# A change to a kernel

A Trainium2 kernel in Tile for eight cores. Each change is traced through the code before it is run; then its result is given, and at the end why.

## The inputs

From the reference program:

~~~python
kernel_name = 'mk_seq_postln_d1_jaxref_r8_1f2560'
_drawn_inputs = setup_float32
def setup_float32(seed: int=0):
    np.random.seed(seed)
    _w = jnp.asarray
    def _L0_attn_setup():
        import jax, jax.numpy as jnp
        import numpy as np
        import math
        NUM_HEADS = 16
        key = jax.random.key(0)
        ks = jax.random.split(key, 5)
        B, S, D = (2, 256, 256)
        scale = 1.0 / math.sqrt(D)
        return {'x': jax.random.normal(ks[0], (B, S, D), dtype=jnp.float32), 'Wq': jax.random.normal(ks[1], (D, D), dtype=jnp.float32) * scale, 'Wk': jax.random.normal(ks[2], (D, D), dtype=jnp.float32) * scale, 'Wv': jax.random.normal(ks[3], (D, D), dtype=jnp.float32) * scale, 'Wp': jax.random.normal(ks[4], (D, D), dtype=jnp.float32) * scale}
    _L0_attn_in = _L0_attn_setup()
    def _L0_ffn_setup():
        import jax, jax.numpy as jnp
        import numpy as np
        H, I, E, K = (256, 96, 8, 2)
        NUM_LOADED = 8
        key = jax.random.key(0)
        ks = jax.random.split(key, 5)
        scale = 0.02
        return {'hidden_states': jax.random.normal(ks[0], (2, 128, H), dtype=jnp.float32), 'router_w': jax.random.normal(ks[1], (E, H), dtype=jnp.float32) * scale, 'gate_w': jax.random.normal(ks[2], (E, I, H), dtype=jnp.float32) * scale, 'up_w': jax.random.normal(ks[3], (E, I, H), dtype=jnp.float32) * scale, 'down_w': jax.random.normal(ks[4], (E, H, I), dtype=jnp.float32) * scale}
    _L0_ffn_in = _L0_ffn_setup()
    _d = {'L0_attn_x': _L0_attn_in['x'], 'L0_attn_Wq': _L0_attn_in['Wq'], 'L0_attn_Wk': _L0_attn_in['Wk'], 'L0_attn_Wv': _L0_attn_in['Wv'], 'L0_attn_Wp': _L0_attn_in['Wp'], 'L0_ffn_router_w': _L0_ffn_in['router_w'], 'L0_ffn_gate_w': _L0_ffn_in['gate_w'], 'L0_ffn_up_w': _L0_ffn_in['up_w'], 'L0_ffn_down_w': _L0_ffn_in['down_w']}
    _x0 = _d['L0_attn_x']
    _d['L0_attn_x'] = jax.random.normal(jax.random.fold_in(jax.random.key(0), 1), (2, 512, 256), dtype=_x0.dtype)
    del _x0
    return _d
def setup_float32(seed=0):
    import zlib
    import numpy as np
    out = dict(_drawn_inputs(seed))
    spreads = {}
    factors = {'L0_ffn_router_w': 8.0,
     'L0_ffn_gate_w': 7.777,
     'L0_ffn_up_w': 7.713,
     'L0_ffn_down_w': 7.692}
    for name, (base, spread) in spreads.items():
        noise = np.random.default_rng([zlib.crc32(name.encode()), seed]).standard_normal(out[name].shape)
        drawn = base * np.exp(spread * noise) if base else spread * noise
        out[name] = jnp.asarray(drawn.astype(out[name].dtype))
    for name, factor in factors.items():
        out[name] = (out[name] * factor).astype(out[name].dtype)
    return out
def setup_inputs():
    return {k: jnp.asarray(v).astype(jnp.bfloat16) for k, v in setup_float32(0).items()}
~~~

## The kernel

This version passes the check below. Lines that stand in the diff are not repeated here, as marked.

~~~python
import concourse.bass as bass
import concourse.tile as tile
from concourse import mybir
from concourse.libnrt import (
    PhysicalAddress,
    get_dma_mask_from_physical,
    logical_to_physical_core_id,
)
# ... lines 9 to 38 stand in the diff
                base = arm.logical - rank
                node = arm.node_id_4
                def addr(r):
                    return PhysicalAddress.from_phys(
                        logical_to_physical_core_id(base + r, node), node_id=node
                    )
                dst = addr(0)
                if rank != 0:
                    m = get_dma_mask_from_physical(arm.pa.phys, dst.phys)
                    cc.remote_dma(
                        every[:, rank, :],
                        y[:],
                        remote_sem=recv,
                        pid=dst.pnc,
                        routing_id=dst.rid,
                        dma_engine_mask=m,
                    )
                else:
                    cc.wait_entry_barrier(synchronizes=[every[:]])
                    n = sum(
                        get_dma_mask_from_physical(addr(r).phys, dst.phys).bit_count()
                        for r in range(1, 8)
                    )
                    cc.wait_inc(recv, n, acquire=[every[:]])
        o0 = out[0, :, :].rearrange("(i j) d -> i j d", j=4)
        o1 = out[1, :, :].rearrange("(i j) d -> i j d", j=4)
# ... lines 65 to 357 stand in the diff
~~~

## The check

Each version is built for the chip and then run in the instruction-level simulator with its race detector on. The run must end, and the outputs must be finite and agree with the reference within bounds. A version can fail by a data race, a semaphore race, a deadlock, NaN or inf, wrong values, a read of memory that it has not written, or a refusal by the build. The simulator fills memory that was never written with NaN and refuses most reads of bytes that still belong to an earlier tile. Tile gives a tile its slot at its first write; tiles of one tag take their slots in the order in which the code first writes them, while other ready work may be reordered; a deadlock over slots is found when the kernel is built.

## Change 1, to the kernel above

~~~diff
--- before.py
+++ after.py
@@ -9,30 +9,32 @@
 BF = mybir.dt.bfloat16
 HF = mybir.dt.float16
 F32 = mybir.dt.float32
+I32 = mybir.dt.int32
+U32 = mybir.dt.uint32
 ALU = mybir.AluOpType
 ACTF = mybir.ActivationFunctionType
+AX = mybir.AxisListType
 EPS = 1e-5
+NEG = -1e30
+SE = (256 * EPS) ** 0.5
+ZLO, ZHI = 1e-30, 1e30
+WARM = 44
 def input_shard_spec():
     return {"L0_attn_x": ("core_a", None, None)}
 def kernel(tc, ins, outs):
     nc = tc.nc
     out = outs[0]
-    x = ins["L0_attn_x"]
-    wq, wk, wv, wp = (ins["L0_attn_W" + c] for c in "qkvp")
-    rw = ins["L0_ffn_router_w"]
-    gw, uw, dw = ins["L0_ffn_gate_w"], ins["L0_ffn_up_w"], ins["L0_ffn_down_w"]
     group = [list(range(8))]
     with (
         tc.sbuf_pool(name="c", bufs=1) as cp,
-        tc.psum_pool(name="ps", bufs=5) as pS,
+        tc.psum_pool(name="ps", bufs=4) as pS,
         tc.psum_pool(name="pt", bufs=2) as pT,
         tc.psum_pool(name="po", bufs=1) as pO,
     ):
         every = cp.tile([128, 8, 256], BF, name="every")
         y = cp.tile([128, 256], BF, name="y")
-        nc.gpsimd.memset(every[:].bitcast(mybir.dt.uint32), 0)
         with tc.collective(replica_groups=group, shared_outs=[every[:]], sems=1) as cc:
-            _body(nc, tc, cp, pS, pT, pO, x, wq, wk, wv, wp, rw, gw, uw, dw, y)
+            Layer(tc, cp, pS, pT, pO, ins, y).run()
             (recv,) = cc.sems
             for arm in tc.SwitchCoreId([mybir.EngineType.Pool]):
                 rank = arm.logical % 8
@@ -65,293 +67,448 @@
         nc.sync.dma_start(out=o0[:, 0, :], in_=y[:])
         nc.scalar.dma_start(out=o1, in_=every[:, 4:8, :])
         nc.sync.dma_start(out=o0[:, 1:4, :], in_=every[:, 1:4, :])
-def _body(nc, tc, cp, pS, pT, pO, x, wq, wk, wv, wp, rw, gw, uw, dw, y):
-    V, A, G, T, SP = nc.vector, nc.scalar, nc.gpsimd, nc.tensor, nc.sync
-    def sb(shape, dt, name):
-        return cp.tile(shape, dt, name=name)
-    xs = sb([128, 4, 256], BF, "xs")
-    SP.dma_start(out=xs[:], in_=x[0, :, :].rearrange("(p j) d -> p j d", j=4))
-    wn = {}
-    for k, w, e in (("k", wk, A), ("q", wq, SP), ("v", wv, A), ("p", wp, SP)):
-        wn[k] = sb([128, 2, 256], BF, "w" + k)
-        e.dma_start(out=wn[k][:], in_=w[:, :].rearrange("(b p) d -> p b d", p=128))
-    gn = sb([128, 6, 256], BF, "gn")
-    un = sb([128, 6, 256], BF, "un")
-    dn = sb([128, 2, 768], BF, "dn")
-    rn = sb([8, 256], BF, "rn")
-    SP.dma_start(
-        out=gn[:], in_=gw[:, :, :].rearrange("e i d -> (e i) d").rearrange("(t p) d -> p t d", p=128)
-    )
-    SP.dma_start(
-        out=un[:], in_=uw[:, :, :].rearrange("e i d -> (e i) d").rearrange("(t p) d -> p t d", p=128)
-    )
-    for hb in range(2):
-        G.dma_start(
-            out=dn[:, hb, :].rearrange("p (e i) -> p e i", e=8),
-            in_=dw[:, hb * 128 : hb * 128 + 128, :].rearrange("e p i -> p e i"),
+def head_slot(s, c, r):
+    return s // 2, 4 * c + 2 * (s % 2) + r
+class Layer:
+    def __init__(self, tc, cp, pS, pT, pO, ins, y):
+        self.tc, self.nc = tc, tc.nc
+        self.cp, self.pS, self.pT, self.pO = cp, pS, pT, pO
+        self.ins, self.y = ins, y
+    def sb(self, shape, dt, name):
+        return self.cp.tile(shape, dt, name=name)
+    def s_bank(self, name, shape=(128, 512), dt=F32):
+        return self.pS.tile(list(shape), dt, name=name, tag="s")
+    def t_bank(self, name, shape=(128, 1024), dt=BF):
+        return self.pT.tile(list(shape), dt, name=name, tag="t")
+    def run(self):
+        self.load()
+        self.constants()
+        self.project()
+        self.early()
+        self.attention()
+        self.weights()
+        w2, r2, rz = self.rest(self.O, "m")
+        bad = self.check(rz)
+        nc = self.nc
+        flag = nc.values_load(
+            bad[0:1, 0:1],
+            engines=[
+                mybir.EngineType.PE,
+                mybir.EngineType.Activation,
+                mybir.EngineType.DVE,
+                mybir.EngineType.Pool,
+            ],
+            min_val=0,
+            max_val=1,
         )
-    G.dma_start(out=rn[:], in_=rw[:, :])
-    id32 = sb([128, 128], F32, "id32")
-    G.memset(id32[:], 0.0)
-    G.affine_select(
-        out=id32[:], in_=id32[:], compare_op=ALU.not_equal, fill=1.0, base=0,
-        pattern=[[-1, 128]], channel_multiplier=1,
-    )
-    idb = sb([128, 128], BF, "idb")
-    V.tensor_copy(idb[:], id32[:])
-    idh = sb([128, 128], HF, "idh")
-    V.tensor_copy(idh[:], id32[:])
-    cen = sb([128, 2, 256], BF, "cen")
-    G.memset(cen[:], -1.0 / 256)
-    for a in range(2):
-        V.tensor_scalar(
-            out=cen[:, a, a * 128 : a * 128 + 128], in0=id32[:], scalar1=-1.0 / 256, scalar2=None, op0=ALU.add
+        with self.tc.If(flag > 0, preferred_fallthrough_block=False):
+            O = self.attention_true_max()
+            w2b, r2b, _ = self.rest(O, "f")
+            nc.vector.tensor_copy(w2[:], w2b[:])
+            nc.vector.tensor_copy(r2[:], r2b[:])
+        nc.vector.tensor_scalar(out=self.y[:], in0=w2[:, 0:256], scalar1=r2[:], scalar2=None, op0=ALU.mult)
+    def load(self):
+        nc, sb, ins = self.nc, self.sb, self.ins
+        V, A, G, SP = nc.vector, nc.scalar, nc.gpsimd, nc.sync
+        x = ins["L0_attn_x"][0, :, :].rearrange("(p j) d -> p j d", j=4)
+        self.xs = [sb([128, 2, 256], BF, f"xs{i}") for i in range(2)]
+        SP.dma_start(out=self.xs[0][:], in_=x[:, 0:2, :])
+        A.dma_start(out=self.xs[1][:], in_=x[:, 2:4, :])
+        self.wn = {}
+        for k, e in (("k", SP), ("q", A), ("v", SP), ("p", SP)):
+            self.wn[k] = sb([128, 2, 256], BF, "w" + k)
+            e.dma_start(out=self.wn[k][:], in_=ins["L0_attn_W" + k][:, :].rearrange("(b p) d -> p b d", p=128))
+        self.gn = sb([128, 6, 256], BF, "gn")
+        self.un = sb([128, 6, 256], BF, "un")
+        self.dn = sb([128, 2, 768], BF, "dn")
+        self.rn = sb([8, 256], BF, "rn")
+        for t, k in ((self.gn, "gate"), (self.un, "up")):
+            SP.dma_start(
+                out=t[:],
+                in_=ins[f"L0_ffn_{k}_w"][:, :, :].rearrange("e i d -> (e i) d").rearrange("(t p) d -> p t d", p=128),
+            )
+    def constants(self):
+        nc, sb = self.nc, self.sb
+        V, A, G = nc.vector, nc.scalar, nc.gpsimd
+        idb = self.idb = sb([128, 128], BF, "idb")
+        G.memset(idb[:].bitcast(U32), 0)
+        G.affine_select(
+            out=idb[:], in_=idb[:], compare_op=ALU.not_equal, fill=1.0, base=0,
+            pattern=[[-1, 128]], channel_multiplier=1,
         )
-    M0 = sb([128, 32, 4], F32, "M0")
-    G.memset(M0[:], 1.0)
-    for jj in range(4):
-        sl = M0[32 * jj : 32 * jj + 32].rearrange("p a b -> p (a b)")
-        G.affine_select(
-            out=sl, in_=sl, compare_op=ALU.is_ge, fill=0.0, base=-jj, pattern=[[1, 128]], channel_multiplier=-4
+        G.dma_start(out=self.rn[:], in_=self.ins["L0_ffn_router_w"][:, :])
+        nm0 = sb([128, 32, 4], F32, "nm0")
+        G.memset(nm0[:], 0.0)
+        for jj in range(4):
+            sl = nm0[32 * jj : 32 * jj + 32].rearrange("p a b -> p (a b)")
+            G.affine_select(
+                out=sl, in_=sl, compare_op=ALU.is_ge, fill=NEG, base=-jj, pattern=[[1, 128]], channel_multiplier=-4
+            )
+        dw = self.ins["L0_ffn_down_w"]
+        for hb in range(2):
+            G.dma_start(
+                out=self.dn[:, hb, :].rearrange("p (e i) -> p e i", e=8),
+                in_=dw[:, hb * 128 : hb * 128 + 128, :].rearrange("e p i -> p e i"),
+            )
+        self.Vs = sb([128, 4, 16, 17], HF, "Vs")
+        G.memset(self.Vs[:, :, :, 16:17], 1.0)
+        self.PT = []
+        for kt in range(4):
+            self.PT.append(sb([128, 16, 128], BF, f"PT{kt}"))
+            if kt:
+                G.memset(self.PT[kt][:].bitcast(U32)[:, :, 0 : 16 * kt], 0)
+        self.one = sb([128, 1], F32, "one")
+        G.memset(self.one[:], 1.0)
+        self.ones = sb([1, 128], F32, "ones")
+        G.memset(self.ones[:], 1.0)
+        self.se = sb([1, 1], F32, "se")
+        G.memset(self.se[:], SE)
+        self.mh = sb([128, 1], F32, "mh")
+        G.memset(self.mh[:], -0.5)
+        idh = self.idh = sb([128, 128], HF, "idh")
+        V.tensor_copy(idh[:], idb[:])
+        cen = self.cen = sb([128, 2, 256], BF, "cen")
+        V.memset(cen[:], -1.0 / 256)
+        for a in range(2):
+            V.tensor_scalar(
+                out=cen[:, a, a * 128 : a * 128 + 128], in0=idb[:], scalar1=-1.0 / 256, scalar2=None, op0=ALU.add
+            )
+        pm = self.pm = sb([128, 2], F32, "pm")
+        V.reduce_sum(out=pm[:], in_=idb[:].rearrange("p (a r e) -> p r a e", r=2, e=16), axis=AX.XY)
+        self.jv = nc.vector.partition_id() % 4
+        nm = self.nm = sb([128, 32], BF, "nm")
+        V.tensor_copy(nm[:].unsqueeze(2), nm0[:, :, bass.ds(self.jv, 1)])
+        ab = self.ab = sb([128, 1], F32, "ab")
+    def project(self):
+        nc, sb, idb = self.nc, self.sb, self.idb
+        V, A, G, T = nc.vector, nc.scalar, nc.gpsimd, nc.tensor
+        self.O = [self.pO.tile([128, 512], F32, name=f"O{c}", tag=f"o{c}") for c in range(2)]
+        with self.tc.high_priority(offset=-100000):
+            for i in range(WARM):
+                T.matmul(self.O[1][:, 256:384], idb[:], idb[:], start=True, stop=True, skip_group_check=True)
+        xp = [self.t_bank(f"xp{c}", (128, 4, 128)) for c in range(2)]
+        for j in range(4):
+            for c in range(2):
+                T.transpose(xp[c][:, j, :], self.xs[j // 2][:, j % 2, c * 128 : c * 128 + 128], idb[:])
+        xT = [sb([128, 4, 4, 32], BF, f"xT{c}") for c in range(2)]
+        xq = self.xq = [sb([128, 4, 32], BF, f"xq{c}") for c in range(2)]
+        for c in range(2):
+            (A.copy if c else V.tensor_copy)(
+                xT[c][:].rearrange("p k j q -> p j k q"), xp[c][:].rearrange("p j (k q) -> p j k q", k=4)
+            )
+        for c in range(2):
+            V.tensor_copy(xq[c][:].unsqueeze(2), xT[c][:, :, bass.ds(self.jv, 1), :])
+        xTf = [t[:].rearrange("p k j q -> p (k j q)") for t in xT]
+        xqf = self.xqf = [t[:].rearrange("p k q -> p (k q)") for t in xq]
+        def wtrans(k, eng):
+            ps = self.s_bank("w" + k, (128, 2, 256), BF)
+            for db in range(2):
+                for eb in range(2):
+                    T.transpose(
+                        ps[:, db, eb * 128 : eb * 128 + 128], self.wn[k][:, eb, db * 128 : db * 128 + 128], idb[:]
+                    )
+            t = sb([128, 2, 256], BF, f"W{k}T")
+            eng(t[:], ps[:])
+            return t
+        WkT = wtrans("k", V.tensor_copy)
+        WqT = wtrans("q", A.copy)
+        K0, K1 = self.K0, self.K1 = sb([128, 2, 128], HF, "K0"), sb([128, 2, 384], HF, "K1")
+        ps = self.s_bank("k0", (128, 2, 128))
+        for c in range(2):
+            for db in range(2):
+                T.matmul(ps[:, c, :], WkT[:, db, c * 128 : c * 128 + 128], xTf[db][:, 0:128], start=db == 0, stop=db == 1)
+        A.copy(K0[:], ps[:])
+        Qb = self.Qb = sb([128, 2, 2, 128], HF, "Qb")
+        for par in range(2):
+            ps = self.s_bank(f"q{par}", (128, 2, 128))
+            for c in range(2):
+                for db in range(2):
+                    T.matmul(ps[:, c, :], WqT[:, db, c * 128 : c * 128 + 128], xqf[db], start=db == 0, stop=db == 1)
+            if par:
+                A.mul(Qb[:, :, par, :], ps[:], self.pm[:, par : par + 1])
+            else:
+                V.tensor_scalar(
+                    out=Qb[:, :, par, :], in0=ps[:], scalar1=self.pm[:, par : par + 1], scalar2=None, op0=ALU.mult
+                )
+        for c in range(2):
+            ps = self.t_bank(f"k1{c}", (128, 384), F32)
+            for db in range(2):
+                T.matmul(ps[:], WkT[:, db, c * 128 : c * 128 + 128], xTf[db][:, 128:512], start=db == 0, stop=db == 1)
+            V.tensor_copy(K1[:, c, :], ps[:])
+        WvT = wtrans("v", V.tensor_copy)
+        for k2 in range(2):
+            ps = self.t_bank(f"v{k2}", (128, 512), F32)
+            for kk in range(2):
+                kt = 2 * k2 + kk
+                for db in range(2):
+                    T.matmul(
+                        ps[:, kk * 256 : kk * 256 + 256], xTf[db][:, kt * 128 : kt * 128 + 128], WvT[:, db, :],
+                        start=db == 0, stop=db == 1,
+                    )
+            V.tensor_copy(
+                self.Vs[:, 2 * k2 : 2 * k2 + 2, :, 0:16].rearrange("p k h e -> p (k h) e"),
+                ps[:].rearrange("p (k e) -> p k e", e=16),
+            )
+    def early(self):
+        pass
+    def scores(self, out, s, c, kt, qs, **kw):
+        rows = slice(32 * s, 32 * s + 32)
+        k = self.K0[rows, c, :] if kt == 0 else self.K1[rows, c, kt * 128 - 128 : kt * 128]
+        self.nc.tensor.matmul(out, k, self.Qb[rows, c, :, qs], **kw)
+    def attention(self):
+        nc = self.nc
+        V, A, G, T = nc.vector, nc.scalar, nc.gpsimd, nc.tensor
+        PT, Vs, O = self.PT, self.Vs, self.O
+        first = [True, True]
+        def unit(s, kts):
+            ps = self.s_bank(f"s{s}{kts[0]}")
+            off = 0
+            views = []
+            st = True
+            for kt in kts:
+                nq = 128 - 32 * kt
+                v = ps[:, off : off + 4 * nq].rearrange("p (c r q) -> p c r q", c=2, r=2)
+                for c in range(2):
+                    self.scores(v[:, c], s, c, kt, slice(32 * kt, 128), start=st, stop=False, skip_group_check=True)
+                    st = False
+                views.append((kt, nq, v))
+                off += 4 * nq
+            for kt, nq, v in views:
+                T.matmul(
+                    v[:, :, :, 0:32].rearrange("p c r q -> p (c r) q"), self.idb[:],
+                    self.nm[:].unsqueeze(1).broadcast_to([128, 4, 32]), start=False, stop=True, skip_group_check=True,
+                )
+            for kt, nq, v in views:
+                pt = PT[kt][:].rearrange("p (c g r) q -> p c g r q", c=2, r=2)[:, :, s]
+                A.activation(pt[:, :, :, 32 * kt : 128], v, ACTF.Exp, scale=0.25)
+            for kt, nq, v in views:
+                for c in range(2):
+                    for r in range(2):
+                        G2, g = head_slot(s, c, r)
+                        T.matmul(
+                            O[G2][:, 17 * g : 17 * g + 17], PT[kt][:, 8 * c + 2 * s + r, :],
+                            Vs[:, kt, 8 * c + 2 * s + r, :], start=first[G2], stop=kt == 3, skip_group_check=True,
+                        )
+                        first[G2] = False
+        for G2 in range(2):
+            for kts in ((0,), (1,), (2, 3)):
+                for s in (2 * G2, 2 * G2 + 1):
+                    unit(s, kts)
+        A.activation(self.ab[:], self.one[:], ACTF.Silu)
+    def weights(self):
+        nc, sb, idb, cen = self.nc, self.sb, self.idb, self.cen
+        V, A, G, T = nc.vector, nc.scalar, nc.gpsimd, nc.tensor
+        wp = sb([128, 2, 256], BF, "wpp")
+        for a in range(2):
+            G.tensor_copy(
+                wp[:, a, :].rearrange("p (g c k) -> p g c k", g=2, c=2),
+                self.wn["p"][:, a, :].rearrange("p (c g k) -> p g c k", g=2, c=2),
+            )
+        rt = self.t_bank("rt", (128, 2, 8))
+        for db in range(2):
+            T.transpose(rt[:, db, :], self.rn[:, db * 128 : db * 128 + 128], idb[0:8, 0:8])
+        rT = sb([128, 2, 8], BF, "rT")
+        V.tensor_copy(rT[:], rt[:])
+        rp = self.t_bank("rp", (128, 2, 8), F32)
+        for db in range(2):
+            for a in range(2):
+                T.matmul(rp[:, db, :], cen[:, a, db * 128 : db * 128 + 128], rT[:, a, :], start=a == 0, stop=a == 1)
+        RT = self.RT = [sb([128, 2, 8], BF, f"RT{i}") for i in range(2)]
+        V.tensor_copy(RT[0][:], rp[:])
+        V.tensor_tensor(out=RT[1][:], in0=rp[:], in1=RT[0][:], op=ALU.subtract)
+        pr = self.t_bank("pr", (128, 2, 8), F32)
+        for db in range(2):
+            n = 0
+            for a in range(2):
+                for i in range(2):
+                    T.matmul(
+                        pr[:, db, :], wp[:, a, db * 128 : db * 128 + 128], RT[i][:, a, :], start=n == 0, stop=n == 3
+                    )
+                    n += 1
+        PR = self.PR = [sb([128, 2, 8], HF, f"PR{i}") for i in range(2)]
+        V.tensor_copy(PR[0][:], pr[:])
+        V.tensor_tensor(out=PR[1][:], in0=pr[:], in1=PR[0][:], op=ALU.subtract)
+        WpT = self.WpT = sb([128, 2, 256], HF, "WpT")
+        ps = self.t_bank("wpc", (128, 512), F32)
+        for db in range(2):
+            for a in range(2):
+                T.matmul(
+                    ps[:, db * 256 : db * 256 + 256], wp[:, a, db * 128 : db * 128 + 128], cen[:, a, :],
+                    start=a == 0, stop=a == 1,
+                )
+        V.tensor_copy(WpT[:].rearrange("p d e -> p (d e)"), ps[:])
+        gT = self.gT = sb([128, 2, 768], BF, "gT")
+        uT = self.uT = sb([128, 2, 768], BF, "uT")
+        for nat, dst in ((self.gn, gT), (self.un, uT)):
+            for db in range(2):
+                w = self.t_bank("gu")
+                for t in range(6):
+                    T.transpose(w[:, t * 128 : t * 128 + 128], nat[:, t, db * 128 : db * 128 + 128], idb[:])
+                V.tensor_copy(dst[:, db, :], w[:, 0:768])
+        dT = self.dT = sb([128, 6, 256], BF, "dT")
+        for j2 in range(3):
+            ps = self.t_bank("dps", (128, 512), F32)
+            for jj in range(2):
+                j = 2 * j2 + jj
+                for hb in range(2):
+                    T.matmul(
+                        ps[:, jj * 256 : jj * 256 + 256], self.dn[:, hb, j * 128 : j * 128 + 128], cen[:, hb, :],
+                        start=hb == 0, stop=hb == 1,
+                    )
+            A.copy(dT[:, 2 * j2 : 2 * j2 + 2, :].rearrange("p j d -> p (j d)"), ps[:])
+    def rest(self, O, p):
+        nc, idb, cen, xqf = self.nc, self.idb, self.cen, self.xqf
+        sb = lambda shape, dt, name: self.sb(shape, dt, p + name)
+        V, A, G, T = nc.vector, nc.scalar, nc.gpsimd, nc.tensor
+        WpT, RT, PR = self.WpT, self.RT, self.PR
+        rz = sb([128, 16, 1], F32, "rz")
+        on = [sb([128, 8, 16], HF, f"on{c}") for c in range(2)]
+        oT = [sb([128, 128], HF, f"oT{c}") for c in range(2)]
+        for c in range(2):
+            Ov = O[c][:, 0:136].rearrange("p (h e) -> p h e", e=17)
+            V.reciprocal(rz[:, 8 * c : 8 * c + 8], Ov[:, :, 16:17])
+            V.tensor_tensor(
+                out=on[c][:], in0=Ov[:, :, 0:16], in1=rz[:, 8 * c : 8 * c + 8].broadcast_to([128, 8, 16]), op=ALU.mult
+            )
+            ops = self.t_bank(f"{p}ops{c}", (128, 128), HF)
+            T.transpose(ops[:], on[c][:].rearrange("p h e -> p (h e)"), self.idh[:])
+            V.tensor_copy(oT[c][:], ops[:])
+        zt = [self.s_bank(f"{p}zt{b}", (128, 128)) for b in range(2)]
+        ap = self.s_bank(p + "ap", (128, 257))
+        L = self.t_bank(p + "L", (128, 8), F32)
+        for b in range(2):
+            for a in range(2):
+                T.matmul(zt[b][:], cen[:, a, b * 128 : b * 128 + 128], xqf[a], start=a == 0, stop=False)
+        for a in range(2):
+            T.matmul(ap[:, 0:256], xqf[a], cen[:, a, :], start=a == 0, stop=False, skip_group_check=True)
+        T.matmul(ap[:, 256:257], self.ones[:], self.se[:], start=False, stop=False, skip_group_check=True)
+        for a in range(2):
+            for i in range(2):
+                T.matmul(L[:], xqf[a], RT[i][:, a, :], start=a + i == 0, stop=False)
+        for c in range(2):
+            for b in range(2):
+                T.matmul(zt[b][:], WpT[:, c, b * 128 : b * 128 + 128], oT[c][:], start=False, stop=c == 1)
+            T.matmul(ap[:, 0:256], oT[c][:], WpT[:, c, :], start=False, stop=c == 1, skip_group_check=True)
+            for i in range(2):
+                T.matmul(L[:], oT[c][:], PR[i][:, c, :], start=False, stop=c + i == 2)
+        zT = [sb([128, 128], BF, f"zT{b}") for b in range(2)]
+        V.tensor_copy(zT[0][:], zt[0][:])
+        A.copy(zT[1][:], zt[1][:])
+        junk = sb([128, 257], F32, "junk")
+        var = sb([128, 1], F32, "var")
+        A.activation(junk[:], ap[:], ACTF.Square, scale=1.0 / 16, accum_out=var[:])
+        r = sb([128, 1], F32, "r")
+        G.tensor_tensor(out=r[:], in0=var[:], in1=self.mh[:], op=ALU.pow)
+        m8 = sb([128, 8], F32, "m8")
+        V.max(out=m8[:], in_=L[:])
+        nb = sb([128, 1], F32, "nb")
+        V.tensor_scalar(out=nb[:], in0=m8[:, 0:1], scalar1=m8[:, 1:2], scalar2=-0.5, op0=ALU.add, op1=ALU.mult)
+        dL = sb([128, 8], F32, "dL")
+        V.tensor_scalar(out=dL[:], in0=L[:], scalar1=nb[:], scalar2=None, op0=ALU.add)
+        mk0 = sb([128, 8], F32, "mk0")
+        V.tensor_scalar(out=mk0[:], in0=L[:], scalar1=m8[:, 1:2], scalar2=0.5, op0=ALU.is_ge, op1=ALU.mult)
+        th = sb([128, 8], F32, "th")
+        A.activation(th[:], dL[:], ACTF.Tanh, scale=r[:])
+        mk = sb([128, 8], F32, "mk")
+        V.tensor_scalar(out=mk[:], in0=mk0[:], scalar1=r[:], scalar2=None, op0=ALU.mult)
+        rc = sb([128, 8, 1], BF, "rc")
+        V.scalar_tensor_tensor(
+            out=rc[:].rearrange("p e o -> p (e o)"), in0=th[:], scalar=1.0, in1=mk[:], op0=ALU.add, op1=ALU.mult
         )
-    jv = nc.vector.partition_id() % 4
-    mask = sb([128, 32], BF, "mask")
-    V.tensor_copy(mask[:].unsqueeze(2), M0[:, :, bass.ds(jv, 1)])
-    PT = []
-    for kt in range(4):
-        PT.append(sb([128, 16, 128], BF, f"PT{kt}"))
-        if kt:
-            G.memset(PT[kt][:, :, 0 : 32 * kt], 0.0)
-    Vs = sb([128, 4, 16, 17], HF, "Vs")
-    G.memset(Vs[:, :, :, 16:17], 1.0)
-    WqT = sb([128, 2, 2, 256], BF, "WqT")
-    G.memset(WqT[:], 0.0)
-    def wide(name):
-        return pT.tile([128, 1024], BF, name="tr_" + name, tag="t")
-    xp = wide("x")
-    xpv = xp[:].rearrange("p (c j q) -> p c j q", c=2, j=4)
-    for c in range(2):
-        for j in range(4):
-            T.transpose(xpv[:, c, j, :], xs[:, j, c * 128 : c * 128 + 128], idb[:])
-    xT = sb([128, 2, 4, 4, 32], BF, "xT")
-    for c in range(2):
+        zr = sb([128, 256], F32, "zr")
+        fp = self.s_bank(p + "fp", (128, 256))
+        sg = [sb([128, 384], BF, f"sg{f}") for f in range(2)]
+        su = [sb([128, 4, 96], BF, f"su{f}") for f in range(2)]
+        hs = [sb([128, 4, 96], BF, f"h{f}") for f in range(2)]
+        hT = [sb([128, 3, 128], BF, f"hT{f}") for f in range(2)]
+        gp, up = [None] * 2, [None] * 2
+        for f in range(2):
+            sl = slice(384 * f, 384 * f + 384)
+            gp[f] = self.s_bank(f"{p}g{f}", (128, 384))
+            up[f] = self.s_bank(f"{p}u{f}", (128, 384)) if f == 0 else self.t_bank(f"{p}u{f}", (128, 384), F32)
+            for ps, w in ((gp[f], self.gT), (up[f], self.uT)):
+                for b in range(2):
+                    T.matmul(ps[:], zT[b][:], w[:, b, sl], start=b == 0, stop=b == 1)
+            A.activation(sg[f][:], gp[f][:], ACTF.Silu, scale=r[:])
+            V.tensor_tensor(
+                out=su[f][:].rearrange("p e i -> p (e i)"), in0=up[f][:], in1=sg[f][:], op=ALU.mult
+            )
+        A.mul(zr[:], ap[:, 0:256], r[:])
+        for f in range(2):
+            (V if f else G).tensor_tensor(
+                out=hs[f][:], in0=su[f][:], in1=rc[:, 4 * f : 4 * f + 4].broadcast_to([128, 4, 96]), op=ALU.mult
+            )
+            hp = self.t_bank(f"{p}hp{f}", (128, 3, 128))
+            hf = hs[f][:].rearrange("p e i -> p (e i)")
+            for t in range(3):
+                T.transpose(hp[:, t, :], hf[:, t * 128 : t * 128 + 128], idb[:])
+            (V.tensor_copy if f else A.copy)(hT[f][:], hp[:])
+        for t in range(6):
+            T.matmul(fp[:], hT[t // 3][:, t % 3, :], self.dT[:, t, :], start=t == 0, stop=t == 5)
+        w2 = sb([128, 257], F32, "w2")
+        G.memset(w2[:, 256:257], SE)
+        V.tensor_tensor(out=w2[:, 0:256], in0=fp[:], in1=zr[:], op=ALU.add)
+        var2 = sb([128, 1], F32, "var2")
+        A.activation(junk[:], w2[:], ACTF.Square, scale=1.0 / 16, accum_out=var2[:])
+        r2 = sb([128, 1], F32, "r2")
+        G.tensor_tensor(out=r2[:], in0=var2[:], in1=self.mh[:], op=ALU.pow)
+        return w2, r2, rz
+    def check(self, rz):
+        nc, sb = self.nc, self.sb
+        V, G, T = nc.vector, nc.gpsimd, nc.tensor
+        rzf = rz[:].rearrange("p h o -> p (h o)")
+        ge = sb([128, 16], F32, "ge")
+        G.tensor_scalar(out=ge[:], in0=rzf, scalar1=ZLO, scalar2=None, op0=ALU.is_ge)
+        le = sb([128, 16], F32, "le")
+        G.tensor_scalar(out=le[:], in0=rzf, scalar1=ZHI, scalar2=None, op0=ALU.is_le)
+        ok = sb([128, 16], F32, "ok")
+        G.tensor_tensor(out=ok[:], in0=ge[:], in1=le[:], op=ALU.mult)
+        n = self.t_bank("n", (1, 16), F32)
+        T.matmul(n[:], self.one[:], ok[:], start=True, stop=True)
+        mn = sb([1, 1], F32, "mn")
+        V.tensor_reduce(out=mn[:], in_=n[:], axis=AX.X, op=ALU.min)
+        bad = sb([1, 1], I32, "bad")
+        V.tensor_scalar(out=bad[:], in0=mn[:], scalar1=127.5, scalar2=None, op0=ALU.is_lt)
+        return bad
+    def attention_true_max(self):
+        nc, sb, idb = self.nc, self.sb, self.idb
+        V, A, G, T = nc.vector, nc.scalar, nc.gpsimd, nc.tensor
+        nb = sb([128, 8, 128], F32, "nb8")
+        G.memset(nb[:], 0.0)
+        for b in range(2):
+            G.affine_select(
+                out=nb[:, 4 * b : 4 * b + 4, :], in_=nb[:, 4 * b : 4 * b + 4, :], compare_op=ALU.is_ge, fill=NEG, base=-b,
+                pattern=[[0, 4], [-1, 128]], channel_multiplier=1,
+            )
+        nmq = sb([128, 4, 4, 32], F32, "nmq")
         V.tensor_copy(
-            xT[:, c].rearrange("p k j q -> p j k q"),
-            xpv[:, c].rearrange("p j (k q) -> p j k q", k=4),
+            nmq[:].rearrange("p k j q -> p j k q"),
+            nb[:, bass.ds(3 - self.jv, 4), :].rearrange("p j (k q) -> p j k q", k=4),
         )
-    xq = sb([128, 2, 128], BF, "xq")
-    V.tensor_copy(xq[:].unsqueeze(2), xpv[:, :, bass.ds(jv, 1), :])
-    xTf = xT[:].rearrange("p c k j q -> p c (k j q)")
-    def wtrans(k):
-        ps = wide(k)
-        v = ps[:, 0:512].rearrange("p (d e) -> p d e", d=2)
-        for db in range(2):
-            for eb in range(2):
-                T.transpose(
-                    v[:, db, eb * 128 : eb * 128 + 128], wn[k][:, eb, db * 128 : db * 128 + 128], idb[:]
+        O = [self.pO.tile([128, 512], F32, name=f"fO{c}", tag=f"o{c}") for c in range(2)]
+        for h in range(16):
+            c, s, r = h // 8, (h % 8) // 2, h % 2
+            ps = self.s_bank("fs")
+            rows = slice(32 * s, 32 * s + 32)
+            q = self.Qb[rows, c, r, :]
+            T.matmul(ps[:, 0:128], q, self.K0[rows, c, :], start=True, stop=True, skip_group_check=True)
+            T.matmul(ps[:, 128:512], q, self.K1[rows, c, :], start=False, stop=True, skip_group_check=True)
+            sm = sb([128, 512], F32, f"fsm{h}")
+            V.tensor_tensor(out=sm[:], in0=ps[:], in1=nmq[:].rearrange("p k j q -> p (k j q)"), op=ALU.add)
+            mx = sb([128, 1], F32, f"fmx{h}")
+            V.reduce_max(out=mx[:], in_=sm[:], axis=AX.X)
+            V.tensor_scalar(out=mx[:], in0=mx[:], scalar1=-0.25, scalar2=None, op0=ALU.mult)
+            P = sb([128, 512], BF, f"fP{h}")
+            A.activation(P[:], sm[:], ACTF.Exp, bias=mx[:], scale=0.25)
+            pp = self.t_bank("fp", (128, 4, 128))
+            for kt in range(4):
+                T.transpose(pp[:, kt, :], P[:, kt * 128 : kt * 128 + 128], idb[:])
+            pt = sb([128, 4, 128], BF, f"fpt{h}")
+            V.tensor_copy(pt[:], pp[:])
+            half, g = head_slot(s, c, r)
+            for kt in range(4):
+                T.matmul(
+                    O[half][:, 17 * g : 17 * g + 17], pt[:, kt, :], self.Vs[:, kt, h, :], start=g + kt == 0, stop=kt == 3,
+                    skip_group_check=True,
                 )
-        return v
-    kp = wtrans("k")
-    WkT = sb([128, 2, 256], BF, "WkT")
-    A.copy(WkT[:], kp)
-    qp = wtrans("q")
-    for par in range(2):
-        f = lambda ap: ap.rearrange("p d (h r e) -> p d h r e", r=2, e=16)[:, :, :, par, :]
-        for db in range(2):
-            V.tensor_copy(f(WqT[:, :, par, :])[:, db], f(qp)[:, db])
-    vp = wtrans("v")
-    WvT = sb([128, 2, 256], BF, "WvT")
-    A.copy(WvT[:], vp)
-    KT = sb([128, 2, 512], HF, "KT")
-    for c in range(2):
-        ps = pS.tile([128, 512], F32, name=f"kps{c}", tag="s")
-        for db in range(2):
-            T.matmul(ps[:], WkT[:, db, c * 128 : c * 128 + 128], xTf[:, db, :], start=db == 0, stop=db == 1)
-        (V.tensor_copy if c else A.copy)(KT[:, c, :], ps[:])
-    Qb = sb([128, 2, 2, 128], HF, "Qb")
-    ps = pS.tile([128, 512], F32, name="qps", tag="s")
-    for c in range(2):
-        for par in range(2):
-            o = ps[:].rearrange("p (c r q) -> p c r q", c=2, r=2)[:, c, par, :]
-            for db in range(2):
-                T.matmul(o, WqT[:, db, par, c * 128 : c * 128 + 128], xq[:, db, :], start=db == 0, stop=db == 1)
-    V.tensor_copy(Qb[:].rearrange("p c r q -> p (c r q)"), ps[:])
-    for k2 in range(2):
-        ps = pS.tile([128, 512], F32, name=f"vps{k2}", tag="s")
-        for kk in range(2):
-            kt = 2 * k2 + kk
-            for db in range(2):
-                T.matmul(
-                    ps[:, kk * 256 : kk * 256 + 256], xTf[:, db, kt * 128 : kt * 128 + 128], WvT[:, db, :],
-                    start=db == 0, stop=db == 1,
-                )
-        (V.tensor_copy if k2 else A.copy)(
-            Vs[:, 2 * k2 : 2 * k2 + 2, :, 0:16].rearrange("p k h e -> p (k h) e"),
-            ps[:].rearrange("p (k e) -> p k e", e=16),
-        )
-    xi = sb([128, 256], F32, "xi")
-    V.tensor_copy(xi[:].unsqueeze(1), xs[:, bass.ds(jv, 1), :])
-    xm = sb([128, 1], F32, "xm")
-    V.reduce_sum(out=xm[:], in_=xi[:], axis=mybir.AxisListType.X)
-    V.tensor_scalar(out=xm[:], in0=xm[:], scalar1=-1.0 / 256, scalar2=None, op0=ALU.mult)
-    xc = sb([128, 256], F32, "xc")
-    V.tensor_scalar(out=xc[:], in0=xi[:], scalar1=xm[:], scalar2=None, op0=ALU.add)
-    O = pO.tile([128, 16, 17], F32, name="O", tag="o")
-    first = True
-    def unit(s, kts):
-        nonlocal first
-        n = sum(4 * (128 - 32 * kt) for kt in kts)
-        ps = pS.tile([128, 512], F32, name=f"s{s}_{kts[0]}", tag="s")
-        off = 0
-        views = []
-        for kt in kts:
-            nq = 128 - 32 * kt
-            v = ps[:, off : off + 4 * nq].rearrange("p (c r q) -> p c r q", c=2, r=2)
-            for c in range(2):
-                T.matmul(
-                    v[:, c], KT[32 * s : 32 * s + 32, c, kt * 128 : kt * 128 + 128],
-                    Qb[32 * s : 32 * s + 32, c, :, 32 * kt : 128], start=True, stop=True,
-                )
-            views.append((kt, nq, v))
-            off += 4 * nq
-        for kt, nq, v in views:
-            pt = PT[kt][:].rearrange("p (c g r) q -> p c g r q", c=2, r=2)[:, :, s]
-            A.activation(pt[:, :, :, 32 * kt : 128], v, ACTF.Exp, scale=0.25)
-            dg = pt[:, :, :, 32 * kt : 32 * kt + 32]
-            V.tensor_tensor(
-                out=dg, in0=dg, in1=mask[:].unsqueeze(1).unsqueeze(1).broadcast_to([128, 2, 2, 32]), op=ALU.mult
-            )
-        for kt, nq, v in views:
-            for c in range(2):
-                for r in range(2):
-                    h = 8 * c + 2 * s + r
-                    T.matmul(
-                        O[:, h, :], PT[kt][:, h, :], Vs[:, kt, h, :], start=first, stop=kt == 3,
-                        skip_group_check=True,
-                    )
-                    first = False
-    for s in range(4):
-        unit(s, (0,))
-    for s in range(4):
-        unit(s, (1,))
-    for s in range(4):
-        unit(s, (2, 3))
-    WpT = sb([128, 2, 256], HF, "WpT")
-    ps = pT.tile([128, 512], F32, name="wpc", tag="t")
-    for db in range(2):
-        for a in range(2):
-            T.matmul(
-                ps[:, db * 256 : db * 256 + 256], wn["p"][:, a, db * 128 : db * 128 + 128], cen[:, a, :],
-                start=a == 0, stop=a == 1,
-            )
-    V.tensor_copy(WpT[:].rearrange("p d e -> p (d e)"), ps[:])
-    gT = sb([128, 2, 768], BF, "gT")
-    uT = sb([128, 2, 768], BF, "uT")
-    for nat, dst in ((gn, gT), (un, uT)):
-        for db in range(2):
-            w = wide("gu")
-            for t in range(6):
-                T.transpose(w[:, t * 128 : t * 128 + 128], nat[:, t, db * 128 : db * 128 + 128], idb[:])
-            V.tensor_copy(dst[:, db, :], w[:, 0:768])
-    dT = sb([128, 6, 256], BF, "dT")
-    for j2 in range(3):
-        ps = pT.tile([128, 512], F32, name="dps", tag="t")
-        for jj in range(2):
-            j = 2 * j2 + jj
-            for hb in range(2):
-                T.matmul(
-                    ps[:, jj * 256 : jj * 256 + 256], dn[:, hb, j * 128 : j * 128 + 128], cen[:, hb, :],
-                    start=hb == 0, stop=hb == 1,
-                )
-        V.tensor_copy(dT[:, 2 * j2 : 2 * j2 + 2, :].rearrange("p j d -> p (j d)"), ps[:])
-    rT = sb([128, 2, 8], F32, "rT")
-    w = wide("r")
-    for db in range(2):
-        T.transpose(w[:, db * 8 : db * 8 + 8], rn[:, db * 128 : db * 128 + 128], idb[0:8, 0:8])
-    V.tensor_copy(rT[:].rearrange("p d e -> p (d e)"), w[:, 0:16])
-    rz = sb([128, 16, 1], F32, "rz")
-    V.reciprocal(rz[:], O[:, :, 16:17])
-    on = sb([128, 16, 16], HF, "on")
-    V.tensor_tensor(out=on[:], in0=O[:, :, 0:16], in1=rz[:].broadcast_to([128, 16, 16]), op=ALU.mult)
-    ops = pT.tile([128, 2, 128], HF, name="ops", tag="t")
-    onf = on[:].rearrange("p h e -> p (h e)")
-    for db in range(2):
-        T.transpose(ops[:, db, :], onf[:, db * 128 : db * 128 + 128], idh[:])
-    oT = sb([128, 2, 128], HF, "oT")
-    V.tensor_copy(oT[:], ops[:])
-    ap = pS.tile([128, 256], F32, name="ap", tag="s")
-    for db in range(2):
-        T.matmul(ap[:], oT[:, db, :], WpT[:, db, :], start=db == 0, stop=db == 1)
-    SE = (256 * EPS) ** 0.5
-    z = sb([128, 257], F32, "z")
-    G.memset(z[:, 256:257], SE)
-    w2 = sb([128, 257], F32, "w2")
-    G.memset(w2[:, 256:257], SE)
-    mh = sb([128, 1], F32, "mh")
-    G.memset(mh[:], -0.5)
-    V.tensor_tensor(out=z[:, 0:256], in0=ap[:], in1=xc[:], op=ALU.add)
-    zs = pT.tile([128, 2, 128], F32, name="zs", tag="t")
-    for db in range(2):
-        T.transpose(zs[:, db, :], z[:, db * 128 : db * 128 + 128], id32[:])
-    junk = sb([128, 257], F32, "junk")
-    var = sb([128, 1], F32, "var")
-    A.activation(junk[:], z[:], ACTF.Square, scale=1.0 / 16, accum_out=var[:])
-    zT32 = sb([128, 2, 128], F32, "zT32")
-    zTb = sb([128, 2, 128], BF, "zTb")
-    V.tensor_copy(zT32[:], zs[:])
-    A.copy(zTb[:], zs[:])
-    r = sb([128, 1], F32, "r")
-    G.tensor_tensor(out=r[:], in0=var[:], in1=mh[:], op=ALU.pow)
-    hr = sb([128, 1], F32, "hr")
-    V.tensor_scalar(out=hr[:], in0=r[:], scalar1=0.5, scalar2=None, op0=ALU.mult)
-    L = pO.tile([128, 8], F32, name="L", tag="o")
-    for db in range(2):
-        T.matmul(L[:], zT32[:, db, :], rT[:, db, :], start=db == 0, stop=db == 1)
-    m8 = sb([128, 8], F32, "m8")
-    V.max(out=m8[:], in_=L[:])
-    nb = sb([128, 1], F32, "nb")
-    V.tensor_scalar(out=nb[:], in0=m8[:, 0:1], scalar1=m8[:, 1:2], scalar2=-0.5, op0=ALU.add, op1=ALU.mult)
-    dL = sb([128, 8], F32, "dL")
-    V.tensor_scalar(out=dL[:], in0=L[:], scalar1=nb[:], scalar2=None, op0=ALU.add)
-    mk = sb([128, 8], F32, "mk")
-    V.tensor_scalar(out=mk[:], in0=L[:], scalar1=m8[:, 1:2], scalar2=hr[:], op0=ALU.is_ge, op1=ALU.mult)
-    th = sb([128, 8], F32, "th")
-    A.activation(th[:], dL[:], ACTF.Tanh, scale=r[:])
-    rc = sb([128, 8, 1], BF, "rc")
-    V.scalar_tensor_tensor(
-        out=rc[:].rearrange("p e o -> p (e o)"), in0=th[:], scalar=1.0, in1=mk[:], op0=ALU.add, op1=ALU.mult
-    )
-    h = sb([128, 8, 96], BF, "h")
-    hf = h[:].rearrange("p e i -> p (e i)")
-    sg = sb([128, 768], BF, "sg")
-    su = sb([128, 8, 96], BF, "su")
-    suf = su[:].rearrange("p e i -> p (e i)")
-    for f in range(2):
-        sl = slice(384 * f, 384 * f + 384)
-        gp = pS.tile([128, 384], F32, name=f"gp{f}", tag="s")
-        for db in range(2):
-            T.matmul(gp[:], zTb[:, db, :], gT[:, db, sl], start=db == 0, stop=db == 1)
-        up = pS.tile([128, 384], F32, name=f"up{f}", tag="s")
-        for db in range(2):
-            T.matmul(up[:], zTb[:, db, :], uT[:, db, sl], start=db == 0, stop=db == 1)
-        A.activation(sg[:, sl], gp[:], ACTF.Silu, scale=r[:])
-        V.tensor_tensor(out=suf[:, sl], in0=up[:], in1=sg[:, sl], op=ALU.mult)
-    hp = pT.tile([128, 6, 128], BF, name="hp", tag="t")
-    hT = sb([128, 6, 128], BF, "hT")
-    for f in range(2):
-        es = slice(4 * f, 4 * f + 4)
-        V.tensor_tensor(out=h[:, es], in0=su[:, es], in1=rc[:, es].broadcast_to([128, 4, 96]), op=ALU.mult)
-        for t in range(3 * f, 3 * f + 3):
-            T.transpose(hp[:, t, :], hf[:, t * 128 : t * 128 + 128], idb[:])
-        (V.tensor_copy if f else A.copy)(hT[:, 3 * f : 3 * f + 3, :], hp[:, 3 * f : 3 * f + 3, :])
-    fp = pS.tile([128, 256], F32, name="fp", tag="s")
-    for t in range(6):
-        T.matmul(fp[:], hT[:, t, :], dT[:, t, :], start=t == 0, stop=t == 5)
-    V.scalar_tensor_tensor(
-        out=w2[:, 0:256], in0=z[:, 0:256], scalar=r[:], in1=fp[:], op0=ALU.mult, op1=ALU.add
-    )
-    var2 = sb([128, 1], F32, "var2")
-    A.activation(junk[:], w2[:], ACTF.Square, scale=1.0 / 16, accum_out=var2[:])
-    r2 = sb([128, 1], F32, "r2")
-    G.tensor_tensor(out=r2[:], in0=var2[:], in1=mh[:], op=ALU.pow)
-    V.tensor_scalar(out=y[:], in0=w2[:, 0:256], scalar1=r2[:], scalar2=None, op0=ALU.mult)
+        return O
~~~

### Trace

**1. Hunks in order.**
- Header: `I32`, `U32`, `AX`, `NEG`, `SE`, `ZLO`, `ZHI` and `WARM` are added, and the `ins` unpacking goes.
- Pools: `ps` goes from 5 to 4 bufs. `po` keeps bufs=1, but now carries tags `o0` and `o1`.
- The memset of `every` is deleted. `_body` becomes `Layer(...).run()`.
- Body: Q is masked by `pm`, the causal mask becomes a PE addition of `nm`, and O splits into two banks with permuted heads. Centring of x moves to PE, router weights split into high and low parts, and a guarded true-max fallback runs under `tc.If`.

**2. PSUM space.** `ps` takes 4 banks, `pt` 2, and `po` 1 for each of two tags. The sum is 8 of 8. The widest tiles, [128,512] F32 and [128,1024] BF, are 2048 bytes each, one bank.

**3. Slots of tag `s`.** In `rest`, first writes run zt0, zt1, ap, g0, u0, g1, fp; the early `fp` tile call takes nothing. With four slots, u0 needs zt0 released, whose only reader is the `zT[0]` copy. Likewise g1 needs zt1, copied by ScalarE. fp needs g0, read by Silu. `ap` stays until `A.mul(zr...)`, which does not depend on fp. No cycle.

**4. Slots of tag `t`.** In `rest` the order is ops0, ops1, L, u1, hp0, hp1, with n following in `check`. L needs ops0 copied. u1 needs ops1 copied. hp0 needs L's readers, `V.max`, `dL` and `mk0`, none of which waits on hp0. hp1 needs u1 read by `su[1]`. In `weights` each tile is copied out before the second one after it. This closes too.

**5. Warm-up writes.** `O[1][:, 256:384]` is written 44 times with start=True, while attention uses columns 0:136. Could stale written-bits corrupt O[1]? The first attention matmul there, at s=2, kt=0, c=0, r=0, has `start=first[G2]` true. By the Trainium skill's PSUM page, this clears the bank's bits over the quadrants written. M=128 covers all four. Later slots overwrite on first touch and then accumulate. O[0] gets the same treatment at s=0.

**6. Score units.** For kts=(0,), nq=128 and the two c matmuls fill 512 columns; only the first has start. c=1 finds clear bits and overwrites. For (2,3), offsets are 0..255 and 256..383, with one start. The mask matmul then adds `idb.T @ nm` onto set bits in the first 32 columns of each (c,r). Zero times -1e30 is finite, and exp gives 0. Could two row tiles meet in one bank? Scores of a unit use only rows 32s..32s+31, and the mask matmul spans all rows including that group. The page's warning concerns distinct row tiles of one tiling mode, and one unit holds no two of them.

**7. Mask and Q.** `nm0` uses the old `affine_select` condition with fill NEG over zeros, so it is the additive form of M0. `pm[p,r]` sums the identity over a and e, giving 1 where (p//16)%2 equals r. Multiplying Q by it replaces the zero-padded WqT. PT's uint32 memset covers 16*kt words, 32*kt bf16 columns: 96 for kt=3. Exp writes the rest.

**8. Head permutation.** For s=3, c=1, r=1, `head_slot` gives bank 1, g=4+2+1=7, so on/oT rows 112..127. `wp` destination index is G*128+c*64+k with k=32+16+e: 128+64+48+e, block 1 row 112+e. The source is c*128+G*64+k = 240+e, head 15. These agree.

**9. LayerNorm and router.** cen entries -1/256 and 255/256 are exact in bf16. `zt`, `ap` and `L` add the x term and the attention term. In `ap`, columns 0:256 start first; column 256 then gets SE by a K=1 matmul on a clear bit. Square at scale 1/16 gives mean square plus EPS. RT and PR keep high and low parts; L has the old meaning. `mk0` times r matches the old hr form.

**10. Operands.** GpSimd works on SBUF only (`wp`, `hs`, `ge`, `le`, `ok`, pow). Each VectorE op has at most one PSUM tensor. `bad` is int32 and written in full. The If body uses PE, Activation, DVE and Pool, exactly the engines loaded.

**11. Fallback.** The fO tiles reuse o0 and o1 after the main reciprocal and multiply. Starts fall at h=0 and h=4, the first of each half. `3 - self.jv` selects inclusive masks for j<=jv and strict ones after. SBUF names with prefixes m and f do not clash with `mh`, `mn`, `fsm`, `fP` or `fpt`. Its per-head tiles add about 64 KiB; space is ample.

**12. `every` without its memset.** Who writes these bytes before `in_=every[:, 4:8, :]` and `every[:, 1:4, :]`? On rank 0, ranks 1 to 7 write slots 1..7, and `cc.wait_inc(recv, n, acquire=[every[:]])` orders them; slot 0 comes from `y`. All 28 x 256 elements read from slots 4:8 and 1:4 are covered. On ranks 1 to 7, nothing writes local `every`: `remote_dma` lands on `dst=addr(0)`. Yet the output DMAs stand outside the switch and run there also, so they copy unwritten bytes into those cores' `out`.

**13. Does that count?** Those ranks previously emitted zeros in slots 1..7, which cannot agree with the reference, so only rank 0's output can be the compared one. Whether a plain DMA of unwritten bytes into an uncompared output is refused is not visible in the printed lines, and the Trainium skill does not say. This suspicion stays open. Tile still sees a writer of `every` in the acquire.

**14. Weighing.** Slots, bits, head order, masks and operands close. The riskiest access is the output read of `every`; on rank 0 `cc.wait_inc` with acquire closes it, while on other ranks it yields NaN that no arithmetic consumes. The forecast is a pass, with a never-written read as the chief alternative.

Verdict before the run: it passes the check (chance of passing: 62 in 100).

### Result

The version read memory that it had not written, or went out of bounds.

~~~text
concourse.bass_interp.WorkerFailure: Worker process crashed during simulation: 7 (exit code 1)
Worker 7 raised RuntimeError: Attempt to read data for sbuf tensor every_106 (id: 6) accessed memory that's uninitialized
~~~

## Trying a fix

Steps 12 and 13 already found this fault. Worker 7's message names `every_106`, the local `every` of a core other than rank 0: `remote_dma` fills only `addr(0)`, yet the output DMAs read `every` on every core. The deleted memset was its only writer there, so it has to return.

~~~diff
--- before.py
+++ after.py
@@ -34,4 +34,5 @@
         every = cp.tile([128, 8, 256], BF, name="every")
         y = cp.tile([128, 256], BF, name="y")
+        nc.gpsimd.memset(every[:].bitcast(U32), 0)
         with tc.collective(replica_groups=group, shared_outs=[every[:]], sems=1) as cc:
             Layer(tc, cp, pS, pT, pO, ins, y).run()
~~~

The memset writes all 8 x 256 columns on every core before the collective opens, just as in the passing version, so the output DMAs find written bytes. The collective still names `every` in `shared_outs` and opens after the memset, as in the passing version, which keeps the remote writes after the zeros. No space is added. The remaining risk is a second fault in the rewritten body, such as the runtime branch, slots or the reads of partial tiles, although worker 7 apparently reached the output DMAs. Chance of passing: 85 in 100.

The patched version passed the check.

The pass confirms that the missing local writes were the whole failure; the patched version was not run on a chip. The patch cures the fault and gives up only the change's removal of the memset. The words "Steps 12 and 13 already found this fault" go too far: step 13 leaves it open. That "worker 7 apparently reached the output DMAs" did not show the body sound, since the run stopped before the outputs were compared.

## Why change 1 failed

The check's text names a read of memory that the version has not written as a way to fail; here that holds for a plain DMA out of SBUF on any worker, whether or not that core's output is compared. Before the change the memset ahead of the collective protected both output DMAs.

On a chip, only the checker objects, likely: the stale bytes are copied to `out` on ranks 1 to 7 and feed no arithmetic, and rank 0 is untouched. Not run.

The trace in hindsight. Step 12 holds the cause. Step 13 then went wrong by asking whether the output is compared and leaving the refusal "not visible in the printed lines". The check names "a read of memory that it has not written", with no exemption for a core or for a plain DMA, and that decided the case before the run. Step 13's closing remark that Tile sees a writer of `every` settled nothing, since the acquire stands only in rank 0's arm and the `remote_dma` destination is the remote core's buffer. Step 14 ranked the certain read below a pass. It also said that the read "yields NaN that no arithmetic consumes", but the run stopped at the read itself.

A smaller slip. Step 12's "28 x 256 elements" is wrong: slots 1 to 7 hold 7 x 256 = 1792 elements per partition.

To carry over. When a change deletes the initialisation of a receive buffer, list its local writers on every rank, including ranks that only send, and compare them with each read placed after the switch; a plain DMA's read of unwritten SBUF bytes fails even if that core's output is not compared.
